# A change to a kernel

A Trainium2 kernel in raw Bass. Each change is traced through the code before it is run; then its result is given, and at the end why.

## The inputs

From the reference program:

~~~python
kernel_name = 'mk_gps_d2_gnn_r16_1d46fa'
~~~

The reference program's inputs, by name, type and shape:

~~~text
x: float32 [3125, 256]
src: int32 [100000]
dst: int32 [100000]
L0_gnn_W_ae: float32 [256, 512]
L0_gnn_b_ae: float32 [512]
L0_gnn_W1: float32 [512, 512]
L0_gnn_b1: float32 [512]
L0_gnn_W2: float32 [512, 256]
L0_gnn_b2: float32 [256]
L0_mix_Wq: float32 [256, 256]
L0_mix_Wkv: float32 [512, 256]
L0_mix_Wproj: float32 [256, 256]
L0_mix_bproj: float32 [256]
L0_ffn_W_gat: float32 [256, 16]
L0_ffn_att_src: float32 [4, 4]
L0_ffn_att_dst: float32 [4, 4]
L0_ffn_b_gat: float32 [16]
L0_ffn_ln_gamma: float32 [16]
L0_ffn_ln_beta: float32 [16]
L0_ffn_W1: float32 [4, 256, 512]
L0_ffn_b1: float32 [4, 512]
L0_ffn_W2: float32 [4, 512, 256]
L0_ffn_b2: float32 [4, 256]
L0_ffn_edge_index: int32 [2, 65536]
L1_gnn_W1: float32 [256, 256]
L1_gnn_W2: float32 [256, 256]
L1_mix_Wqkv: float32 [768, 256]
L1_mix_bqkv: float32 [768]
L1_mix_Wproj: float32 [256, 256]
L1_mix_bproj: float32 [256]
L1_mix_temperature: float32 [1, 8, 1, 1]
L1_ffn_Wr: float32 [256, 8]
L1_ffn_br: float32 [8]
L1_ffn_W1: float32 [8, 256, 256]
L1_ffn_b1: float32 [8, 256]
L1_ffn_g1: float32 [8, 256]
L1_ffn_be1: float32 [8, 256]
L1_ffn_m1: float32 [8, 256]
L1_ffn_v1: float32 [8, 256]
L1_ffn_W2: float32 [8, 256, 256]
L1_ffn_b2: float32 [8, 256]
L1_ffn_g2: float32 [8, 256]
L1_ffn_be2: float32 [8, 256]
L1_ffn_m2: float32 [8, 256]
L1_ffn_v2: float32 [8, 256]
L1_ffn_Wo: float32 [8, 256, 256]
L1_ffn_bo: float32 [8, 256]
~~~

## The kernel

This version passes the check below. Parts that the changes do not touch are left out, as marked.

~~~python
from contextlib import ExitStack, contextmanager
import concourse.bass as bass
from concourse import mybir
ALU = mybir.AluOpType
ACT = mybir.ActivationFunctionType
F32 = mybir.dt.float32
F32R = mybir.dt.float32r
BF16 = mybir.dt.bfloat16
FP16 = mybir.dt.float16
I32 = mybir.dt.int32
I16 = mybir.dt.int16
AX = mybir.AxisListType
RMAX = bass.bass_isa.ReduceOp.max
ds = bass.ds
N = 3125
C = 256
T = 25
P = N // T
G = 5
TG = T // G
NG = TG * P
HALVES = ((0, 313), (313, 312))
HID = 512
# ... lines 24 to 29 left out
HEADS = 8
DH = C // HEADS
# ... lines 32 to 40 left out
LISTROWS = ELIST // SLOTS + 125 + 1
# ... lines 42 to 44 left out
PIECE = 16
# ... lines 46 to 57 left out
HROW = 16
# ... lines 59 to 70 left out
def graph_kernel(nc, a, out):
    with ExitStack() as top:
        part_sems = []
        def sem(name):
            part_sems.append(nc.alloc_semaphore(name=name))
            return part_sems[-1]
# ... lines 77 to 84 left out
        ps = top.enter_context(nc.psum_tensor("ps", [128, 8, 512], F32))
# ... lines 86 to 100 left out
        dinv = keep("dinv", [P, T])
# ... lines 102 to 111 left out
        class Steps:
            def __init__(self, eng, finished):
                self.eng, self.sem, self.base, self.n = eng, finished, 0, 0
            def __call__(self, ins, by_itself=False):
                self.n += 1
                ins.then_inc(self.sem, 1)
                if by_itself:
                    alone(self.eng, self.sem, self.base + self.n)
                else:
                    self.eng.wait_ge(self.sem, self.base + self.n)
            def late(self, ins, behind):
                self.n += 1
                ins.then_inc(self.sem, 1)
                alone(self.eng, self.sem, self.base + self.n - behind)
            def settle(self):
                self.eng.wait_ge(self.sem, self.base + self.n)
            @contextmanager
            def loop(self, count, each):
                base, n = self.base, self.n
                with self.eng.Fori(0, count) as i:
                    self.base, self.n = i * each + (base + n), 0
                    yield i
                    assert self.n == each, self.n
                if isinstance(count, int):
                    self.base, self.n = base, n + count * each
                else:
                    self.base, self.n = count * each + (base + n), 0
# ... lines 139 to 141 left out
        def load_all(eng, loads, landed):
            for dst, src in loads:
                eng.dma_start(dst, src).then_inc(landed, 16)
            eng.wait_ge(landed, 16 * len(loads))
        def row(name):
            return a[name].rearrange("(a n) -> a n", a=1)
        def rows(name, n):
            return a[name].partition_broadcast(n)
        def column_chunks(name):
            return a[name].rearrange("(c p) -> p c", p=128)
        def weight(ap):
            return ap.rearrange("(c p) n -> p c n", p=128)
# ... lines 154 to 171 left out
        with ExitStack() as phase:
            def s(name, shape, dt=F32):
                return phase.enter_context(nc.sbuf_tensor(name, shape, dt))
# ... lines 175 to 181 left out
            with ExitStack() as prep, nc.Block() as block:
# ... lines 183 to 218 left out
                dve_step = sem("prep_dve")
# ... lines 220 to 231 left out
                rows_out = sem("prep_rows_out")
# ... lines 233 to 540 left out
        class FoldedWeights:
# ... lines 542 to 552 left out
            def load(self, sp):
                with nc.allow_non_contiguous_dma(reason="biases as columns"):
                    for dst, src in ((self.w_ae, weight(a["L0_gnn_W_ae"])), (self.b_ae, column_chunks("L0_gnn_b_ae")),
                                     (self.w1, weight(a["L0_gnn_W1"]))):
                        sp.dma_start(dst[:], src).then_inc(self.landed, 16)
# ... lines 558 to 585 left out
        with sorting, nc.Block() as block:
# ... lines 587 to 658 left out
            dve_step = sem("places_dve")
# ... lines 660 to 794 left out
            def _(act):
                folded.evict(act)
                with act.Fori(0, PIECES // 2) as two:
                    for i in range(2):
                        piece = two * 2 + i
                        alone(act, counted, piece + 3)
                        nc.scalar.activation(chunk_counts[:, 0:OWN, ds(piece * PIECE, PIECE)],
                                             ps[:, 4 + i, 0:PIECE * OWN].rearrange("p (c d) -> p d c", d=OWN),
                                             ACT.Copy).then_inc(counts_out, 1)
                for f in range(OWN // FIVE):
                    act.wait_ge(scanned, f + 1)
                    nc.scalar.activation(upto_hi[:, f * FIVE:(f + 1) * FIVE, :].rearrange("p d c -> p (d c)"),
                                         upto[f % 2][:], ACT.Copy).then_inc(hi_out, 1)
# ... lines 808 to 811 left out
                def make_slots(piece, i, four):
                    act.wait_ge(act_slots, piece * (PIECE // 2) + (PIECE + four * 2))
                    for k in range(2):
                        c = four * 4 + 2 * k + 1
                        nc.scalar.activation(slot_sq[:, k, :], row_iota[:, 0:SLOTS], ACT.Square, bias=slot_of[i][:, c:c + 1],
                                             scale=-1.0).then_inc(slots_squared, 1)
                    for k in range(2):
# ... lines 819 to 821 left out
                        nc.scalar.activation(slot_hot[:, c % RING, :], slot_sq[:, k, :], ACT.Relu,
                                             bias=code[:, ds(piece * PIECE + c, 1)],
                                             scale=neg_code[:, ds(piece * PIECE + c, 1)]).then_inc(act_slots, 1)
# ... lines 825 to 848 left out
                nc.scalar.activation(list_codes, psflat[:, 6 * 512:6 * 512 + LISTROWS], ACT.Copy).then_inc(codes_out, 1)
                act.wait_ge(list_back, 1)
                whole = LISTROWS // 128
                nc.scalar.activation(list_turned[:, 0:whole, :].rearrange("p r s -> p (r s)"), psflat[:, 0:whole * 128],
                                     ACT.Copy).then_inc(list_back_out, 1)
                nc.scalar.activation(list_turned[0:LISTROWS % 128, whole, :], psflat[0:LISTROWS % 128, whole * 128:whole * 128 + 128],
                                     ACT.Copy).then_inc(list_back_out, 1)
            @block.vector
            def _(dve):
# ... lines 858 to 924 left out
                def pick(piece, i):
# ... lines 926 to 932 left out
                    step(nc.vector.tensor_tensor(pos[i][:], pos[i][:], ps[:, 4 + i, PIECE * OWNX:PIECE * (OWNX + 1)],
                                                 ALU.subtract))
                    dve.sem_inc(pos_made, 1)
                    step(nc.vector.tensor_scalar(row_of[i][:], pos[i][:], -(SLOTS - 1) / 2, 1.0 / SLOTS, ALU.add, ALU.mult))
                    step(nc.vector.tensor_scalar(row_of[i][:], row_of[i][:], ROUND, ROUND, ALU.add, ALU.subtract))
# ... lines 938 to 955 left out
                with step.loop(PIECES // 2 - 1, 14) as two:
# ... lines 957 to 966 left out
                step(nc.vector.tensor_scalar(most[:], most[:], ROUND, ROUND, ALU.add, ALU.subtract))
# ... lines 968 to 971 left out
                whole = LISTROWS // 128
                step(nc.vector.tensor_copy(list_rows[:, 0:whole, :], list_turned[:, 0:whole, :].bitcast(I16)))
                step(nc.vector.tensor_copy(list_rows[0:LISTROWS % 128, whole, :],
                                           list_turned[0:LISTROWS % 128, whole, :].bitcast(I16)))
                dve.sem_inc(list_ready, 1)
        class Parts:
            def __init__(self, tag, stack, width=C):
# ... lines 979 to 984 stand in the diff
                step(nc.vector.tensor_copy(third(0), whole))
                step(nc.vector.tensor_tensor(left, whole, third(0), ALU.subtract))
                step(nc.vector.tensor_copy(third(1), left))
                return nc.vector.tensor_tensor(third(2), left, third(1), ALU.subtract)
            def write(self, step, j, t, rows):
                whole = self.whole[:, ds(t, 1), 0:C].rearrange("p t c -> p (t c)")
                step(nc.vector.tensor_scalar(whole, rows, dinv[:, ds(t, 1)], None, ALU.mult))
                return self.split(step, whole, self.left[:, j, :],
                                  lambda i: self.thirds[:, ds(t, 1), i, 0:C].rearrange("p t c -> p (t c)"))
            def write_scales(self, step):
                step(nc.vector.tensor_copy(self.whole[:, :, C], dinv[:]))
                step(self.split(step, self.whole[:, :, C], self.left[:, 0, 0:T], lambda i: self.thirds[:, :, i, C]))
        def layer_norm(tag, xnT, parts=None, spill=False, pool_program=None, load=None):
            with ExitStack() as phase, nc.Block() as block:
                def s(name, shape, dt=F32):
                    return phase.enter_context(nc.sbuf_tensor(f"{tag}_{name}", shape, dt))
# ... lines 1001 to 1007 left out
                if parts:
                    parts.buffers(tag, phase)
                spilled = sem(f"{tag}_spilled")
                dve_step = sem(f"{tag}_dve")
# ... lines 1012 to 1016 left out
                first_out = sem(f"{tag}_first_third")
                whole_out = sem(f"{tag}_whole")
                left_out = sem(f"{tag}_left")
                second_out = sem(f"{tag}_second_third")
                third_out = sem(f"{tag}_last_third")
                def scaled(t):
                    return parts.whole[:, t, 0:C]
                def third(i, t):
                    return parts.thirds[:, t, i, 0:C]
                @block.vector
                def _(dve):
                    step = Steps(dve, dve_step)
                    step(nc.vector.tensor_tensor(neg_mean[:], stats[:, :, 1], stats[:, :, 4], ALU.add))
                    step(nc.vector.tensor_tensor(diff[:], stats[:, :, 1], stats[:, :, 4], ALU.subtract))
# ... lines 1031 to 1037 left out
                    if parts and parts.width > C:
                        parts.write_scales(step)
                    for t in range(T + 2 if parts else 0):
                        if t < T:
                            dve.wait_ge(transposed, t + 1)
                            if t >= TG:
                                dve.wait_ge(whole_out, t - TG + 1)
                            nc.vector.tensor_scalar(xs[:, t % TG, :], xres[:, t, :], neg_mean[:, t:t + 1],
                                                    rstd[:, t:t + 1], ALU.add, ALU.mult).then_inc(xs_ready, 1)
                        if 1 <= t <= T:
                            b = t - 1
                            dve.wait_ge(first_out, b + 1)
                            if b >= TG:
                                dve.wait_ge(third_out, b - TG + 1)
                            nc.vector.scalar_tensor_tensor(parts.left[:, b % TG, :], xs[:, b % TG, :], dinv[:, b:b + 1],
                                                           third(0, b), ALU.mult, ALU.subtract).then_inc(left_out, 1)
                        if t >= 2:
                            b = t - 2
                            dve.wait_ge(left_out, b + 1)
                            dve.wait_ge(second_out, b + 1)
                            nc.vector.tensor_tensor(third(2, b), parts.left[:, b % TG, :], third(1, b),
                                                    ALU.subtract).then_inc(third_out, 1)
# ... lines 1060 to 1080 left out
                def _(act):
# ... lines 1082 to 1084 left out
                    for t in range(T + 1 if parts else 0):
                        if t < T:
                            act.wait_ge(xs_ready, t + 1)
                            nc.scalar.activation(third(0, t), xs[:, t % TG, :], ACT.Copy,
                                                 scale=dinv[:, t:t + 1]).then_inc(first_out, 1)
                            nc.scalar.activation(scaled(t), xs[:, t % TG, :], ACT.Copy,
                                                 scale=dinv[:, t:t + 1]).then_inc(whole_out, 1)
                        if t >= 1:
                            b = t - 1
                            act.wait_ge(left_out, b + 1)
                            nc.scalar.activation(third(1, b), parts.left[:, b % TG, :],
                                                 ACT.Copy).then_inc(second_out, 1)
                            act.wait_ge(transposed, b + (TG + 1))
                            nc.scalar.activation(xnT[:, :, b * P:(b + 1) * P],
                                                 ps[:, b % TG, 0:2 * P].rearrange("p (c n) -> p c n", c=2),
                                                 ACT.Copy).then_inc(copied, 1)
                    if not parts:
                        with act.Fori(0, G) as g:
                            for j in range(TG):
                                t = g * TG + j
                                alone(act, transposed, t + (TG + 1))
                                nc.scalar.activation(xnT[:, :, ds(t * P, P)],
                                                     ps[:, j, 0:2 * P].rearrange("p (c n) -> p c n", c=2),
                                                     ACT.Copy).then_inc(copied, 1)
# ... lines 1109 to 1121 left out
        class TilesAhead:
# ... lines 1123 to 1125 left out
            def load(self, sp):
                for t, b in enumerate(self.near):
                    sp.dma_start(b[:, 0:N], adjacency[t, :, :]).then_inc(self.landed[t], 16)
        def aggregate_feed(tag, phase, parts, ahead, given=()):
# ... lines 1130 to 1180 left out
        def aggregate_and_transpose(tag, parts, aggT, sT, ahead):
            width = C + 1
            with ExitStack() as phase, nc.Block() as block:
# ... lines 1184 to 1210 left out
                def _(act):
                    act.sem_inc(taken, TG)
                    with act.Fori(0, G) as g:
                        for j in range(TG):
                            t = g * TG + j
                            alone(act, summed, t + (TG + 1))
                            nc.scalar.activation(rowsb[:, j, 0:width], ps[0:P, j, 0:width], ACT.Copy,
                                                 scale=dinv[:, ds(t, 1)]).then_inc(taken, 1)
# ... lines 1219 to 1231 left out
        def aggregate_parts_and_transpose(tag, parts, aggT, ahead):
            with ExitStack() as phase, nc.Block() as block:
                sync, begin, tensor, pad, summed, taken = aggregate_feed(tag, phase, parts, ahead)
# ... lines 1235 to 1257 left out
                def _(dve):
# ... lines 1259 to 1261 left out
                    with dve.Fori(0, G) as g:
                        for j in range(TG):
                            t = g * TG + j
                            dve.wait_ge(summed, t + (TG + 1))
                            nc.vector.tensor_scalar(rowsb[:, j, :], ps[0:P, j, 0:C], dinv[:, ds(t, 1)], None,
# ... lines 1267 to 1269 left out
                                                  ps[:, 5 + j % 3, 0:2 * P].rearrange("p (c n) -> p c n", c=2)
                                                  ).then_inc(copied, 1)
        with ExitStack() as layer:
            aggT = layer.enter_context(nc.sbuf_tensor("aggT0", [128, 2, N], F32))
            spare = layer.enter_context(nc.sbuf_tensor("spare0", [128, WIDE], F32))
            sT = spare[0:1, 0:N]
# ... lines 1276 to 1305 stand in the diff
                        pe.wait_ge(landed, 32)
                        with pe.Fori(0, G) as g:
                            piece = 0
                            for first, n in HALVES:
                                for m in range(4):
                                    pe.wait_ge(piece_out, g * 8 + (piece + 1))
                                    o = ps[:, piece % 2, 0:n]
                                    cols = slice(m * 128, (m + 1) * 128)
                                    for c in range(2):
                                        nc.tensor.matmul(o, folded.w[:, c, cols], aggT[:, c, ds(g * NG + first, n)],
                                                         start=(c == 0), stop=False)
# ... lines 1317 to 1324 stand in the diff
                                                            w2[:, c, :], start=(c == 0), stop=(c == 3))
                                last.then_inc(rows_done, 1)
                    @block.scalar
                    def _(act):
                        act.wait_ge(landed, 32)
                        act.sem_inc(piece_out, 2)
                        with act.Fori(0, G) as g:
                            piece = 0
                            for first, n in HALVES:
                                for m in range(4):
                                    act.wait_ge(piece_done, g * 8 + (piece + 1))
# ... lines 1336 to 1350 stand in the diff
                    b2 = phase.enter_context(nc.sbuf_tensor("gcn_b2", [P, C], F32))
                    pre = phase.enter_context(nc.sbuf_tensor("gcn_pre", [P, TG, C], F32))
                    sig = phase.enter_context(nc.sbuf_tensor("gcn_sig", [P, TG, C], F32))
                    b2_landed = sem("gcn_b2_landed")
                    xn_landed = sem("xn0_landed")
                    sig_ready = sem("gcn_sig_ready")
                    added = sem("gcn_added")
# ... lines 1358 to 1362 left out
                    def _(dve):
# ... lines 1364 to 1366 left out
                        with dve.Fori(0, G) as g:
                            for j in range(TG):
                                t = g * TG + j
                                dve.wait_ge(summed, t + (TG + 1))
                                nc.vector.scalar_tensor_tensor(pre[:, j, :], ps[0:P, j, 0:C], dinv[:, ds(t, 1)], b2[:],
# ... lines 1372 to 1376 left out
                    def _(act):
                        act.dma_start(b2[:], rows("L0_gnn_b2", P)).then_inc(b2_landed, 16)
# ... lines 1379 to 1387 left out
            with ExitStack() as mix:
# ... lines 1389 to 1391 left out
                with ExitStack() as phase, nc.Block() as block:
                    def s(name, shape, dt=F32):
                        return phase.enter_context(nc.sbuf_tensor(name, shape, dt))
# ... lines 1395 to 1462 left out
                    def _(act):
                        act.wait_ge(masked, 7)
                        for t in range(T):
                            j = t % TG
                            act.wait_ge(kv_done, t + 1)
                            nc.scalar.activation(kneg[:, j, :], ps[0:P, 2 + t % 4, 0:C], ACT.Relu,
                                                 scale=-1.0).then_inc(k_neg_out, 1)
                            nc.scalar.activation(vx[:, j, :, 0:128],
                                                 ps[0:P, 2 + t % 4, C:2 * C].rearrange("p (a n) -> p a n", a=2),
                                                 ACT.Copy).then_inc(kv_out, 1)
                            act.wait_ge(k_neg_out, t + 1)
                            nc.scalar.activation(kex[:, j, :], kneg[:, j, :], ACT.Exp, scale=-1.0).then_inc(kv_out, 1)
                            for piece in q_after[t]:
                                n = Q_PIECES[piece][1]
                                act.wait_ge(q_done, piece + 1)
                                nc.scalar.activation(neg[:, piece % 4, 0:n], ps[:, piece % 2, 0:n], ACT.Relu,
                                                     scale=-1.0).then_inc(q_neg_out, 1)
                                act.wait_ge(q_neg_out, piece + 1)
                                nc.scalar.activation(ex[:, piece % 4, 0:n], neg[:, piece % 4, 0:n], ACT.Exp,
                                                     scale=-1.0).then_inc(q_exp_out, 1)
# ... lines 1483 to 1500 left out
                with ExitStack() as phase, nc.Block() as block:
                    def s(name, shape, dt=F32):
                        return phase.enter_context(nc.sbuf_tensor(name, shape, dt))
# ... lines 1504 to 1509 left out
                    dve_step = sem("proj0_dve")
# ... lines 1511 to 1514 left out
                    rows_done = sem("proj0_rows")
                    biased = sem("proj0_biased")
                    rows_out = sem("proj0_rows_out")
# ... lines 1518 to 1528 left out
                    def _(pe):
                        for i in range(T + 4):
# ... lines 1531 to 1548 left out
                            if t >= 0:
# ... lines 1550 to 1552 left out
                                if t >= 4:
                                    pe.wait_ge(rows_out, t - 3)
# ... lines 1555 to 1557 left out
                                last.then_inc(rows_done, 1)
                    @block.scalar
                    def _(act):
                        for t in range(T):
                            act.wait_ge(turned, t + 1)
                            if t >= TG:
                                act.wait_ge(rows_done, t - TG + 1)
                            nc.scalar.activation(attT[:, t % TG, :, :].rearrange("p c n -> p (c n)"),
                                                 ps[:, 2 + t % 2, 0:2 * P], ACT.Copy).then_inc(attT_out, 1)
                    @block.vector
                    def _(dve):
                        step = Steps(dve, dve_step)
                        for i in range(T + 6):
# ... lines 1571 to 1583 left out
                            if 0 <= t < T:
                                dve.wait_ge(biased, t // TG + 1)
                                dve.wait_ge(rows_done, t + 1)
                                nc.vector.tensor_tensor(xres[:, t, :], ps[0:P, 4 + t % 4, 0:C], xres[:, t, :],
                                                        ALU.add).then_inc(rows_out, 1)
                            t = i - 6
                            if t >= 0:
                                dve.wait_ge(rows_out, t + 1)
# ... lines 1592 to 1595 left out
        with ExitStack() as layer:
            xnT = layer.enter_context(nc.sbuf_tensor("xnT1", [128, 2, N], F32))
            layer_norm("ln1", xnT)
            first_w1 = layer.enter_context(nc.sbuf_tensor("ew1_0", [128, 2, HID], F32))
            first_w2 = layer.enter_context(nc.sbuf_tensor("ew2_0", [128, 4, C], F32))
# ... lines 1601 to 1603 left out
            def load_expert(sp, e, w1, w2):
                sp.dma_start(w1[:], weight(a["L0_ffn_W1"][e, :, :])).then_inc(w_landed[e % 2], 16)
                sp.dma_start(w2[:], weight(a["L0_ffn_W2"][e, :, :])).then_inc(w_landed[e % 2], 16)
            table_thirds = layer.enter_context(nc.sbuf_tensor("table_thirds", [P, 3, TIERS, HROW, MIDS], BF16))
            with ExitStack() as phase, nc.Block() as block:
                def s(name, shape, dt=F32):
                    return phase.enter_context(nc.sbuf_tensor(name, shape, dt))
# ... lines 1611 to 1615 left out
                left = s("table_left", [P, T, HROW])
                landed = sem("gat_landed")
                piece_done = sem("gat_piece")
                piece_out = sem("gat_piece_out")
                turned = sem("gat_turned")
                turned_out = sem("gat_turned_out")
                dve_step = sem("gat_dve")
# ... lines 1623 to 1693 left out
            with ExitStack() as routed:
                sums_got = routed.enter_context(nc.sbuf_tensor("sums_got", [128, OWN, ACCS], F32))
                with ExitStack() as phase, nc.Block() as block:
                    def s(name, shape, dt=F32):
                        return phase.enter_context(nc.sbuf_tensor(name, shape, dt))
# ... lines 1699 to 1774 left out
                    rows_out = sem("exp0_rows_out")
# ... lines 1776 to 1804 left out
                    dve_step = sem("att_dve")
# ... lines 1806 to 2089 left out
                    w1 = [first_w1, s("ew1_1", [128, 2, HID])]
                    w2 = [first_w2, s("ew2_1", [128, 4, C])]
                    b1 = s("eb1", [128, EXPERTS0, 4])
# ... lines 2093 to 2098 left out
                    piece_out = sem("exp0_piece_out")
                    rows_done = sem("exp0_rows")
                    rows_stored = [sem(f"exp0_stored{j}") for j in range(TG)]
                    @block.sync
                    def _(sp):
                        def load(e):
                            load_expert(sp, e, w1[e % 2], w2[e % 2])
                        with nc.allow_non_contiguous_dma(reason="biases as columns"):
                            sp.dma_start(b2, a["L0_ffn_b2"].rearrange("e c -> (e c)").partition_broadcast(3)
                                         ).then_inc(b2_landed, 16)
                            sp.dma_start(b1[:], a["L0_ffn_b1"].rearrange("e (c p) -> p e c", p=128)).then_inc(b1_landed, 16)
# ... lines 2110 to 2161 left out
                    def _(pe):
                        def piece_of(e, i, g, piece):
                            first, n = HALVES[piece // 4]
                            m = piece % 4
                            pe.wait_ge(piece_out, (g + e * G) * 8 + (piece + 1))
# ... lines 2167 to 2170 left out
                        def row_of(e, i, g, j):
                            run = g + e * G
                            if j == 0:
                                pe.wait_ge(piece_out, run * 8 + 10)
# ... lines 2175 to 2181 left out
                            last.then_inc(rows_done, 1)
# ... lines 2183 to 2243 left out
                    def _(act):
# ... lines 2245 to 2248 left out
                        act.sem_inc(piece_out, 2)
                        act.sem_inc(rows_out, TG)
# ... lines 2251 to 2253 left out
                        def expert(e, start, stop, after_piece=None, after_row=None):
                            with act.Fori(start, stop) as g:
                                piece = 0
                                for first, n in HALVES:
                                    for m in range(4):
                                        alone(act, piece_done, g * 8 + (e * (8 * G) + piece + 1))
                                        nc.scalar.activation(hT[:, m, first:first + n], ps[:, piece % 2, 0:n], ACT.Gelu,
                                                             bias=b1[:, e:e + 1, m]).then_inc(piece_out, 1)
# ... lines 2262 to 2264 left out
                                for j in range(TG):
# ... lines 2266 to 2272 left out
                                    alone(act, rows_done, g * TG + (e * T + j + 1))
                                    nc.scalar.activation(y, ps[0:P, Y_BANK[j], 0:C], ACT.Copy).then_inc(rows_out, 1)
                        def keep_key(b):
                            alone(act, key_back, b + 2)
                            alone(act, key_stored, b * 16 + 16)
                            nc.scalar.activation(key_turned[:], ps[0:TURNED, 7, 0:128], ACT.Copy).then_inc(key_out, 1)
# ... lines 2279 to 2300 left out
                        def gate_steps(rows):
                            if rows == 0:
                                act.wait_ge(var_ready, 1)
                                nc.scalar.activation(gstd, gvar, ACT.Sqrt).then_inc(std_ready, 1)
                            if rows == 3:
                                act.wait_ge(marks_ready, 1)
                                nc.scalar.activation(odds, odds, ACT.Exp).then_inc(odds_ready, 1)
                        act.wait_ge(picks_over, 1)
                        expert(3, 0, 3)
                        expert(3, 3, 4, after_row=gate_steps)
                        expert(3, 4, G)
        end_part()
        with ExitStack() as layer:
            scaled = ExitStack()
# ... lines 2315 to 2323 stand in the diff
                with ExitStack() as phase, nc.Block() as block:
# ... lines 2325 to 2342 stand in the diff
                        pe.wait_ge(landed, 32)
                        with pe.Fori(0, G) as g:
                            piece = 0
                            for first, n in HALVES:
                                for m in range(2):
                                    pe.wait_ge(piece_out, g * 4 + (piece + 1))
                                    for c in range(2):
                                        last = nc.tensor.matmul(ps[:, piece % 2, 0:n], w1[:, c, m * 128:(m + 1) * 128],
                                                                aggT[:, c, ds(g * NG + first, n)],
# ... lines 2352 to 2359 stand in the diff
                                                            start=(c == 0), stop=(c == 1))
                                last.then_inc(rows_done, 1)
                    @block.scalar
                    def _(act):
                        act.sem_inc(piece_out, 2)
                        with act.Fori(0, G) as g:
                            piece = 0
                            for first, n in HALVES:
                                for m in range(2):
                                    act.wait_ge(piece_done, g * 4 + (piece + 1))
# ... lines 2370 to 2384 stand in the diff
                @block.tensor
                def _(pe):
                    tensor(pe, begin(pe))
                @block.vector
                def _(dve):
                    pad(dve)
                    dve.sem_inc(taken, TG)
                    with dve.Fori(0, G) as g:
                        for j in range(TG):
# ... lines 2394 to 2396 left out
                            nc.vector.scalar_tensor_tensor(x_t, ps[0:P, j, 0:C], dinv[:, ds(t, 1)], x_t,
                                                           ALU.mult, ALU.add).then_inc(taken, 1)
            scaled.close()
            u = layer.enter_context(nc.sbuf_tensor("u1", [P, T, C], F32))
            xnT = layer.enter_context(nc.sbuf_tensor("xnT2_again", [128, 2, N], F32))
            with ExitStack() as mix:
# ... lines 2403 to 2422 left out
                AHEAD_TILES = 5
                EARLY_TILES = 4
                SPLIT_TILES = 5
                thirds = m("q_thirds", [P, AHEAD_TILES, HEADS, 3, DH], BF16)
# ... lines 2427 to 2432 left out
                def split(step, t, signal, done):
                    at = t % AHEAD_TILES
                    q_t = u[:, t, 0:C].rearrange("p (h d) -> p h d", h=HEADS)
                    step(nc.gpsimd.tensor_copy(thirds[:, at, :, 0, :], q_t))
                    step(nc.gpsimd.tensor_tensor(less[:], q_t, thirds[:, at, :, 0, :], ALU.subtract))
                    step(nc.gpsimd.tensor_copy(thirds[:, at, :, 1, :], less[:]))
                    nc.gpsimd.tensor_tensor(half_rows[:, at, :, :], q_t[:, :, 0:HALF], q_t[:, :, HALF:DH],
                                            ALU.mult).then_inc(signal, 1)
                    nc.gpsimd.tensor_tensor(thirds[:, at, :, 2, :], less[:], thirds[:, at, :, 1, :],
                                            ALU.subtract).then_inc(signal, 1)
# ... lines 2443 to 2471 left out
                with ExitStack() as phase, nc.Block() as block:
                    def s(name, shape, dt=F32):
                        return phase.enter_context(nc.sbuf_tensor(name, shape, dt))
# ... lines 2475 to 2509 left out
                    dve_step = sem("mix1_dve")
# ... lines 2511 to 2585 left out
                    def _(pe):
# ... lines 2587 to 2607 left out
                        for t in range(T):
# ... lines 2609 to 2613 left out
                            parts = ((4 + t % 2 * 2, slice(0, 2 * C)), (5 + t % 2 * 2, slice(2 * C, 3 * C)))
# ... lines 2615 to 2648 left out
                    def _(act):
# ... lines 2650 to 2668 left out
                        for quad in range(2):
                            act.wait_ge(kv_turned, 1 + quad)
                            nc.scalar.activation(w_main[:, quad, 0, :], ps[:, 4 + quad, 0:128], ACT.Copy,
                                                 scale=factors[:, 0:1])
# ... lines 2673 to 2740 left out
                    def s(name, shape, dt=F32):
                        return phase.enter_context(nc.sbuf_tensor(name, shape, dt))
# ... lines 2743 to 2984 left out
                with ExitStack() as phase, nc.Block() as block:
                    def s(name, shape, dt=F32):
                        return phase.enter_context(nc.sbuf_tensor(name, shape, dt))
# ... lines 2988 to 2990 left out
                    rows_done = sem("proj1_rows")
                    biased = sem("proj1_biased")
                    rows_out = sem("proj1_rows_out")
# ... lines 2994 to 3025 left out
        with ExitStack() as layer:
            xnT = layer.enter_context(nc.sbuf_tensor("xnT3", [128, 2, N], F32))
            shares = layer.enter_context(nc.sbuf_tensor("shares", [P, T, EXPERTS1], F32))
            norm_scale = layer.enter_context(nc.sbuf_tensor("norm_scale", [128, 2, EXPERTS1, 2], F32))
# ... lines 3030 to 3049 left out
            with ExitStack() as phase, nc.Block() as block:
                def s(name, shape, dt=F32):
                    return phase.enter_context(nc.sbuf_tensor(name, shape, dt))
# ... lines 3053 to 3060 left out
                piece_out = sem("router_piece_out")
                turned = sem("router_turned")
                turned_out = sem("router_turned_out")
                dve_step = sem("router_dve")
# ... lines 3065 to 3131 left out
            with ExitStack() as phase, nc.Block() as block:
                def s(name, shape, dt=F32):
                    return phase.enter_context(nc.sbuf_tensor(name, shape, dt))
                w1, w2, wo = ([first, s(f"{n}_1", [128, 2, C])] for n, first in zip(("f1", "f2", "fo"), f_first))
# ... lines 3136 to 3141 left out
                piece_out = sem("exp1_piece_out")
                rows_done = sem("exp1_rows")
                rows_out = sem("exp1_rows_out")
                @block.sync
                def _(sp):
                    def load(i, e):
                        for buf, name in ((w1, "W1"), (w2, "W2"), (wo, "Wo")):
                            sp.dma_start(buf[i][:], a[f"L1_ffn_{name}"][e, :, :].rearrange("e (c p) n -> p (e c) n", p=128)
                                         ).then_inc(w_landed[i], 16)
# ... lines 3151 to 3257 left out
~~~

## The check

Each version is built for the chip and then run in the instruction-level simulator with its race detector on. The run must end, and the outputs must be finite and agree with the reference within bounds. A version can fail by a data race, a semaphore race, a deadlock, NaN or inf, wrong values, a read of memory that it has not written, or a refusal by the build. The simulator fills memory that was never written with NaN and refuses most reads of bytes that still belong to an earlier tile.

## Change 1, to the kernel above

~~~diff
--- before.py
+++ after.py
@@ -979,6 +979,10 @@
                 self.width = width
                 self.whole = stack.enter_context(nc.sbuf_tensor(f"{tag}_u", [P, T, width], F32))
                 self.thirds = stack.enter_context(nc.sbuf_tensor(f"{tag}_u_thirds", [P, T, 3, width], BF16))
+            def third(self, i, t):
+                return self.thirds[:, ds(t, 1), i, 0:C].rearrange("p t c -> p (t c)")
+            def rows(self, t):
+                return self.whole[:, ds(t, 1), 0:C].rearrange("p t c -> p (t c)")
             def buffers(self, tag, stack):
                 self.left = stack.enter_context(nc.sbuf_tensor(f"{tag}_u_left", [P, TG, C], F32))
             def split(self, step, whole, left, third):
@@ -1276,30 +1280,36 @@
             with ExitStack() as conv:
                 near = [conv.enter_context(nc.sbuf_tensor(f"near0_{b}", [128, WIDE], F32)) for b in range(2)]
                 ahead_a, ahead_b = TilesAhead("agg0a", near), TilesAhead("agg0b", near)
+                b1 = conv.enter_context(nc.sbuf_tensor("gcn_b1", [128, 4], F32))
+                w2 = conv.enter_context(nc.sbuf_tensor("gcn_w2", [128, 4, C], F32))
+                landed = sem("mlp0_landed")
+                def load_ahead(sp):
+                    ahead_a.load(sp)
+                    with nc.allow_non_contiguous_dma(reason="biases as columns"):
+                        sp.dma_start(b1[:], column_chunks("L0_gnn_b1")).then_inc(landed, 16)
+                    sp.dma_start(w2[:], weight(a["L0_gnn_W2"])).then_inc(landed, 16)
                 with ExitStack() as first:
                     parts = Parts("agg0", first, C + 1)
                     with ExitStack() as norm:
                         layer_norm("ln0", norm.enter_context(nc.sbuf_tensor("xnT0", [128, 2, N], F32)), parts=parts,
-                                   spill=True, load=ahead_a.load)
+                                   spill=True, load=load_ahead)
                     aggregate_and_transpose("agg0a", parts, aggT, sT, ahead_a)
                 parts = Parts("gcn", conv)
                 with ExitStack() as phase, nc.Block() as block:
                     def s(name, shape, dt=F32):
                         return phase.enter_context(nc.sbuf_tensor(name, shape, dt))
                     parts.buffers("mlp0", phase)
-                    b1 = s("gcn_b1", [128, 4])
-                    w2 = s("gcn_w2", [128, 4, C])
                     h1T = s("h1T", [128, 4, NG])
-                    landed = sem("mlp0_landed")
                     piece_done = sem("mlp0_piece")
                     piece_out = sem("mlp0_piece_out")
                     rows_done = sem("mlp0_rows")
                     rows_out = sem("mlp0_rows_out")
-                    dve_step = sem("mlp0_dve")
+                    first_out = sem("mlp0_first_third")
+                    left_out = sem("mlp0_left")
+                    second_out = sem("mlp0_second_third")
+                    third_out = sem("mlp0_last_third")
                     @block.sync
                     def _(sp):
-                        with nc.allow_non_contiguous_dma(reason="biases as columns"):
-                            load_all(sp, ((b1[:], column_chunks("L0_gnn_b1")), (w2[:], weight(a["L0_gnn_W2"]))), landed)
                         ahead_b.load(sp)
                     @block.tensor
                     def _(pe):
@@ -1317,8 +1327,8 @@
                                     nc.tensor.matmul(o, folded.b[0:1, cols], sT[0:1, ds(g * NG + first, n)],
                                                      start=False, stop=True).then_inc(piece_done, 1)
                                     piece += 1
-                            pe.wait_ge(piece_out, g * 8 + 10)
                             for j in range(TG):
+                                pe.wait_ge(piece_out, g * 8 + (6 if (j + 1) * P <= HALVES[0][1] else 10))
                                 pe.wait_ge(rows_out, g * TG + (j + 1))
                                 for c in range(4):
                                     last = nc.tensor.matmul(ps[0:P, 2 + j, 0:C], h1T[:, c, j * P:(j + 1) * P],
@@ -1336,15 +1346,36 @@
                                     nc.scalar.activation(h1T[:, m, first:first + n], ps[:, piece % 2, 0:n], ACT.Sigmoid,
                                                          bias=b1[:, m:m + 1]).then_inc(piece_out, 1)
                                     piece += 1
+                            for j in range(TG + 1):
+                                t = g * TG + j
+                                if j < TG:
+                                    act.wait_ge(rows_out, t + (TG + 1))
+                                    nc.scalar.activation(parts.third(0, t), parts.rows(t), ACT.Copy).then_inc(first_out, 1)
+                                if j > 0:
+                                    act.wait_ge(left_out, t)
+                                    nc.scalar.activation(parts.third(1, t - 1), parts.left[:, j - 1, :],
+                                                         ACT.Copy).then_inc(second_out, 1)
                     @block.vector
                     def _(dve):
                         dve.sem_inc(rows_out, TG)
-                        step = Steps(dve, dve_step)
-                        with step.loop(G, 4 * TG) as g:
-                            for j in range(TG):
+                        with dve.Fori(0, G) as g:
+                            for j in range(TG + 2):
                                 t = g * TG + j
-                                dve.wait_ge(rows_done, t + 1)
-                                parts.write(step, j, t, ps[0:P, 2 + j, 0:C]).then_inc(rows_out, 1)
+                                if j < TG:
+                                    dve.wait_ge(rows_done, t + 1)
+                                    nc.vector.tensor_scalar(parts.rows(t), ps[0:P, 2 + j, 0:C], dinv[:, ds(t, 1)], None,
+                                                            ALU.mult).then_inc(rows_out, 1)
+                                if 1 <= j <= TG:
+                                    dve.wait_ge(rows_out, t + TG)
+                                    dve.wait_ge(first_out, t)
+                                    nc.vector.tensor_tensor(parts.left[:, j - 1, :], parts.rows(t - 1), parts.third(0, t - 1),
+                                                            ALU.subtract).then_inc(left_out, 1)
+                                if j >= 2:
+                                    dve.wait_ge(left_out, t - 1)
+                                    dve.wait_ge(second_out, t - 1)
+                                    nc.vector.tensor_tensor(parts.third(2, t - 2), parts.left[:, j - 2, :],
+                                                            parts.third(1, t - 2), ALU.subtract).then_inc(third_out, 1)
+                        dve.wait_ge(third_out, T)
                 xnT = aggT
                 with ExitStack() as phase, nc.Block() as block:
                     sync, begin, tensor, pad, summed, taken = aggregate_feed("agg0b", phase, parts, ahead_b, [spare])
@@ -2315,9 +2346,16 @@
             near = [scaled.enter_context(nc.sbuf_tensor(f"near1_{b}", [128, WIDE], F32)) for b in range(2)]
             ahead_a, ahead_b = TilesAhead("agg1a", near), TilesAhead("agg1b", near)
             parts = Parts("gnn1", scaled)
+            w1 = scaled.enter_context(nc.sbuf_tensor("gnn1_w1", [128, 2, C], F32))
+            w2 = scaled.enter_context(nc.sbuf_tensor("gnn1_w2", [128, 2, C], F32))
+            landed = sem("mlp1_landed")
+            def load_ahead(sp):
+                ahead_a.load(sp)
+                sp.dma_start(w1[:], weight(a["L1_gnn_W1"])).then_inc(landed, 16)
+                sp.dma_start(w2[:], weight(a["L1_gnn_W2"])).then_inc(landed, 16)
             with ExitStack() as norm:
                 layer_norm("ln2", norm.enter_context(nc.sbuf_tensor("xnT2", [128, 2, N], F32)), parts=parts, spill=True,
-                           load=ahead_a.load)
+                           load=load_ahead)
             with ExitStack() as conv:
                 aggT = conv.enter_context(nc.sbuf_tensor("aggT1", [128, 2, N], F32))
                 aggregate_parts_and_transpose("agg1a", parts, aggT, ahead_a)
@@ -2325,18 +2363,17 @@
                     def s(name, shape, dt=F32):
                         return phase.enter_context(nc.sbuf_tensor(name, shape, dt))
                     parts.buffers("mlp1", phase)
-                    w1 = s("gnn1_w1", [128, 2, C])
-                    w2 = s("gnn1_w2", [128, 2, C])
                     hT = s("gnn1_hT", [128, 2, NG])
-                    landed = sem("mlp1_landed")
-                    dve_step = sem("mlp1_dve")
+                    first_out = sem("mlp1_first_third")
+                    left_out = sem("mlp1_left")
+                    second_out = sem("mlp1_second_third")
+                    third_out = sem("mlp1_last_third")
                     piece_done = sem("mlp1_piece")
                     piece_out = sem("mlp1_piece_out")
                     rows_done = sem("mlp1_rows")
                     rows_out = sem("mlp1_rows_out")
                     @block.sync
                     def _(sp):
-                        load_all(sp, ((w1[:], weight(a["L1_gnn_W1"])), (w2[:], weight(a["L1_gnn_W2"]))), landed)
                         ahead_b.load(sp)
                     @block.tensor
                     def _(pe):
@@ -2352,8 +2389,8 @@
                                                                 start=(c == 0), stop=(c == 1))
                                     last.then_inc(piece_done, 1)
                                     piece += 1
-                            pe.wait_ge(piece_out, g * 4 + 6)
                             for j in range(TG):
+                                pe.wait_ge(piece_out, g * 4 + (4 if (j + 1) * P <= HALVES[0][1] else 6))
                                 pe.wait_ge(rows_out, g * TG + (j + 1))
                                 for c in range(2):
                                     last = nc.tensor.matmul(ps[0:P, 2 + j, 0:C], hT[:, c, j * P:(j + 1) * P], w2[:, c, :],
@@ -2370,15 +2407,36 @@
                                     nc.scalar.activation(hT[:, m, first:first + n], ps[:, piece % 2, 0:n],
                                                          ACT.Relu).then_inc(piece_out, 1)
                                     piece += 1
+                            for j in range(TG + 1):
+                                t = g * TG + j
+                                if j < TG:
+                                    act.wait_ge(rows_out, t + (TG + 1))
+                                    nc.scalar.activation(parts.third(0, t), parts.rows(t), ACT.Copy).then_inc(first_out, 1)
+                                if j > 0:
+                                    act.wait_ge(left_out, t)
+                                    nc.scalar.activation(parts.third(1, t - 1), parts.left[:, j - 1, :],
+                                                         ACT.Copy).then_inc(second_out, 1)
                     @block.vector
                     def _(dve):
                         dve.sem_inc(rows_out, TG)
-                        step = Steps(dve, dve_step)
-                        with step.loop(G, 4 * TG) as g:
-                            for j in range(TG):
+                        with dve.Fori(0, G) as g:
+                            for j in range(TG + 2):
                                 t = g * TG + j
-                                dve.wait_ge(rows_done, t + 1)
-                                parts.write(step, j, t, ps[0:P, 2 + j, 0:C]).then_inc(rows_out, 1)
+                                if j < TG:
+                                    dve.wait_ge(rows_done, t + 1)
+                                    nc.vector.tensor_scalar(parts.rows(t), ps[0:P, 2 + j, 0:C], dinv[:, ds(t, 1)], None,
+                                                            ALU.mult).then_inc(rows_out, 1)
+                                if 1 <= j <= TG:
+                                    dve.wait_ge(rows_out, t + TG)
+                                    dve.wait_ge(first_out, t)
+                                    nc.vector.tensor_tensor(parts.left[:, j - 1, :], parts.rows(t - 1), parts.third(0, t - 1),
+                                                            ALU.subtract).then_inc(left_out, 1)
+                                if j >= 2:
+                                    dve.wait_ge(left_out, t - 1)
+                                    dve.wait_ge(second_out, t - 1)
+                                    nc.vector.tensor_tensor(parts.third(2, t - 2), parts.left[:, j - 2, :],
+                                                            parts.third(1, t - 2), ALU.subtract).then_inc(third_out, 1)
+                        dve.wait_ge(third_out, T)
             with ExitStack() as phase, nc.Block() as block:
                 sync, begin, tensor, pad, summed, taken = aggregate_feed("agg1b", phase, parts, ahead_b)
                 block.sync(sync)
~~~

### Trace

1. The diff, in order.
- `Parts` gains `third(i, t)` and `rows(t)`: views of `thirds` and `whole`.
- Layer 0: `b1` [128,4] and `w2` [128,4,256] move from the MLP phase to `conv`. `landed` moves too, and `load_ahead` issues both DMAs inside `layer_norm`.
- mlp0 semaphores: `dve_step` goes; `first_out`, `left_out`, `second_out`, `third_out` come. The sync block loses `load_all`.
- mlp0 PE: the single wait at 10 becomes a per-row wait at 6 or 10.
- mlp0 ACT: copies into `third(0)` and `third(1)` after the pieces. DVE: three staggered operations per tile, then a wait for `third_out` at T.
- Layer 1: the same, with `w1` and `w2` of [128,2,256] on `scaled`, and thresholds 4 and 6.

2. Weight loading. Who writes `b1` and `w2` before their first read? `load_ahead` issues two DMAs, each `.then_inc(landed, 16)`. In mlp0 both PE and ACT keep `wait_ge(landed, 32)`, so the full total is required. In mlp1 only PE reads `w1` and `w2`, and it keeps `pe.wait_ge(landed, 32)`. `ahead_a` has its own semaphores, so nothing else increments `landed`. The removed `load_all` took only the SP wait with it, and no other engine leaned on that. The buffers live on `conv` and `scaled`, which stay open through layer_norm and aggregation, so a DMA in flight over a block end lands in bytes nobody else owns. The Python names are rebound only after the `layer_norm` call. The site where `load` is called is left out; it already served `ahead_a.load` once.

3. PE row waits in mlp0. Does row j read columns of `h1T` that are not written? P = 125, so (j+1)*P is 125, 250, 375, 500, 625. Against 313, rows 0 and 1 take 6 and rows 2, 3, 4 take 10. `piece_out` starts at 2. At g=0, value 6 means pieces 0-3, which is all four m over columns 0..312; row 1 reads up to 249. Value 10 means all eight pieces. At g=4 the thresholds are 38 and 42, and the end total is 2+40 = 42. Layer 1 has four pieces per group: 4 is two pieces (both m of the first half), 6 is four, and at g=4 the last is 22 = 2+20. Coverage holds.

4. Does the weaker wait open a PSUM or `h1T` hazard? Pieces use banks 0 and 1, rows use banks 2..6, so ACT may drain piece 7 while rows 0 and 1 go into banks 2 and 3. Piece 0 of group 1 waits for 9, pieces 0..6 drained, bank 0 free; piece 1 waits for 10. ACT overwrites `h1T` in group g+1 only after that group's `piece_done`; the Trainium skill's TensorE page says matmuls start and complete in program order, so the row matmuls of g have finished reading by then.

5. `rows_out` arithmetic. It starts at 5, and tile t's `tensor_scalar` brings it to 6+t. ACT waits for `t + (TG + 1)` = t+6 before reading `rows(t)`: exact. DVE at j waits for `t + TG`, which is tile t-1: exact. PE waits for `g * TG + (j + 1)`: at t=7 that is 8, tiles 0..2 drained, and bank 4 was last used by tile 2. At t=24 it is 25, tiles 0..19. The increment now sits on the `tensor_scalar` itself, the only reader of the bank.

6. The split chain, g=0.
- DVE j=0: rows(0). ACT j=0: third0(0), `first_out`=1.
- DVE j=1: rows(1), then `first_out`>=1, left(0), `left_out`=1. ACT j=1: third0(1), `left_out`>=1, third1(0), `second_out`=1.
- DVE j=2: rows(2), `first_out`>=2, left(1), then `left_out`>=1 and `second_out`>=1, third2(0).
- DVE j=5: no rows; waits for `rows_out`>=10 and `first_out`>=5, left(4); waits for 4 and 4, third2(3).
- DVE j=6: waits for `left_out`>=5 and `second_out`>=5, third2(4). ACT j=5: `left_out`>=5, third1(4).
In the middle trip g=2, j=1, t=11: `first_out`>=11 covers tile 10, and left(10) goes to slot 0. Last, g=4, j=6, t=26: waits for 25 and 25, third2(24). Indices never pass 24. Every read is behind its writer's completion.

7. Is there a cycle? ACT's third1(t-1) needs left(t-1), which needs third0(t-1), issued one ACT trip earlier. DVE's third2(t-2) needs third1(t-2), which needs left(t-2), issued earlier. DVE's rows need PE, and PE rows 2..4 need pieces 4..7, which ACT issues before its split loop. PE's rows of g need DVE tiles of g-1, already done. ACT enters group g+1 after third1 of tile 4, which needs nothing of g+1. The chain always advances.

8. Reuse of `left`. `layer_norm` has `dve.wait_ge(third_out, b - TG + 1)` before overwriting; the new loop has no such wait. Can left(5) at g=1 overwrite slot 0 while a reader is active? The ACT reader is third1(0); DVE already waited for `second_out`>=5 at j=6. The DVE reader is third2(0), issued at j=2; at j=4 DVE waits for `left_out`>=3, the completion of left(2), issued at j=3 behind it. For slot 4, third2(4) is issued last in g=0, and the overwrite is left(9) at g=1, j=5. Before that, at g=1, DVE waits for `rows_out`>=11, the completion of rows(5), issued after third2(4). For slot 3, third2(3) also precedes rows(5). The Trainium skill gives VectorE's queue as strict FIFO, so a later completion covers an earlier read. All five slots are closed.

9. Phase end. `dve.wait_ge(third_out, T)` closes the last write; third2(24) had waited for `second_out`=25, and earlier waits covered `first_out` and `rows_out`. ACT's writes and reads are therefore finished before `left` and `h1T` are freed. The next aggregation reads `thirds` complete.

10. Operand legality and values. ACT reads fp32 SBUF and writes bf16 SBUF; only `tensor_scalar` reads PSUM. The sequence copy, subtract, copy, subtract is the same arithmetic as `split`. The mlp `tensor_scalar` keeps `dinv[:, ds(t, 1)]`. Partition starts are all 0. Each new semaphore has one incrementing engine.

11. Space. `w2` adds 4096 bytes and `b1` 16 bytes before padding, now also during ln0 and both layer 0 aggregations; layer 1 adds 4096 bytes. ln0 is crowded: aggT 25000, parts 25700+38550, xnT 25000, two near buffers, spare, xres and more. WIDE, the feed buffers and the folded weights are left out, so the total cannot be formed.

12. Weighing. No fault follows from the printed lines. The riskiest new access is DVE's overwrite of `left` without the `third_out` wait; it is closed by `rows_out`>=11 (slots 3 and 4) and by `left_out` waits on later instructions (the lower slots). What remains is the unformed space total in ln0 and agg0. The forecast is a pass.

Verdict before the run: it passes the check (chance of passing: 83 in 100).

### Result

The version passed the check. It also gave the right result on a Trainium2 chip.

## Why change 1 passed

A near version failed with a data race:

~~~text
PsumBankConflict: PSUM bank conflict (core 0): DVE READ(ps) and the earlier Activation READ(ps) both use PSUM bank 2, partitions 0-31, and nothing orders them: the earlier instruction is Activation instruction #1546 and engine DVE is only synchronized with Activation instructions through #1543.
Prior Instruction I-6682 : ACT Activation out=[dt.bfloat16@gcn_u_thirds_set:R[Activation_tmp_6680][[19200, 125], [1, 256]]] in=[dt.float32@ps_set+1024:[[4096, 125], [1, 256]], 0, dt.float32@dinv_set:R[Activation_tmp_6674][[25, 125], [1, 1]], 0] func=ActivationFunctionType.Copy  update:S[mlp0_first_third]++1
[cut]
~~~

From that version to this one (the hunks that bear on the fault; 2 others are left out):

~~~diff
--- before.py
+++ after.py
@@ -982,4 +982,6 @@
             def third(self, i, t):
                 return self.thirds[:, ds(t, 1), i, 0:C].rearrange("p t c -> p (t c)")
+            def rows(self, t):
+                return self.whole[:, ds(t, 1), 0:C].rearrange("p t c -> p (t c)")
             def buffers(self, tag, stack):
                 self.left = stack.enter_context(nc.sbuf_tensor(f"{tag}_u_left", [P, TG, C], F32))
@@ -1349,7 +1350,6 @@
                                 t = g * TG + j
                                 if j < TG:
-                                    act.wait_ge(rows_done, t + 1)
-                                    nc.scalar.activation(parts.third(0, t), ps[0:P, 2 + j, 0:C], ACT.Copy,
-                                                         scale=dinv[:, ds(t, 1)]).then_inc(first_out, 1)
+                                    act.wait_ge(rows_out, t + (TG + 1))
+                                    nc.scalar.activation(parts.third(0, t), parts.rows(t), ACT.Copy).then_inc(first_out, 1)
                                 if j > 0:
                                     act.wait_ge(left_out, t)
@@ -1360,22 +1360,20 @@
                         dve.sem_inc(rows_out, TG)
                         with dve.Fori(0, G) as g:
-                            for j in range(TG + 1):
+                            for j in range(TG + 2):
                                 t = g * TG + j
                                 if j < TG:
                                     dve.wait_ge(rows_done, t + 1)
-                                    nc.vector.tensor_scalar(parts.whole[:, ds(t, 1), 0:C].rearrange("p t c -> p (t c)"),
-                                                            ps[0:P, 2 + j, 0:C], dinv[:, ds(t, 1)], None,
-                                                            ALU.mult).then_inc(whole_out, 1)
-                                    dve.wait_ge(whole_out, t + 1)
-                                    dve.wait_ge(first_out, t + 1)
-                                    nc.vector.tensor_tensor(parts.left[:, j, :],
-                                                            parts.whole[:, ds(t, 1), 0:C].rearrange("p t c -> p (t c)"),
-                                                            parts.third(0, t), ALU.subtract).then_inc(left_out, 1)
-                                    dve.sem_inc(rows_out, 1)
-                                if j > 0:
-                                    dve.wait_ge(left_out, t)
-                                    dve.wait_ge(second_out, t)
-                                    nc.vector.tensor_tensor(parts.third(2, t - 1), parts.left[:, j - 1, :],
-                                                            parts.third(1, t - 1), ALU.subtract).then_inc(third_out, 1)
+                                    nc.vector.tensor_scalar(parts.rows(t), ps[0:P, 2 + j, 0:C], dinv[:, ds(t, 1)], None,
+                                                            ALU.mult).then_inc(rows_out, 1)
+                                if 1 <= j <= TG:
+                                    dve.wait_ge(rows_out, t + TG)
+                                    dve.wait_ge(first_out, t)
+                                    nc.vector.tensor_tensor(parts.left[:, j - 1, :], parts.rows(t - 1), parts.third(0, t - 1),
+                                                            ALU.subtract).then_inc(left_out, 1)
+                                if j >= 2:
+                                    dve.wait_ge(left_out, t - 1)
+                                    dve.wait_ge(second_out, t - 1)
+                                    nc.vector.tensor_tensor(parts.third(2, t - 2), parts.left[:, j - 2, :],
+                                                            parts.third(1, t - 2), ALU.subtract).then_inc(third_out, 1)
                         dve.wait_ge(third_out, T)
                 xnT = aggT
@@ -2414,7 +2411,6 @@
                                 t = g * TG + j
                                 if j < TG:
-                                    act.wait_ge(rows_done, t + 1)
-                                    nc.scalar.activation(parts.third(0, t), ps[0:P, 2 + j, 0:C], ACT.Copy,
-                                                         scale=dinv[:, ds(t, 1)]).then_inc(first_out, 1)
+                                    act.wait_ge(rows_out, t + (TG + 1))
+                                    nc.scalar.activation(parts.third(0, t), parts.rows(t), ACT.Copy).then_inc(first_out, 1)
                                 if j > 0:
                                     act.wait_ge(left_out, t)
@@ -2425,22 +2421,20 @@
                         dve.sem_inc(rows_out, TG)
                         with dve.Fori(0, G) as g:
-                            for j in range(TG + 1):
+                            for j in range(TG + 2):
                                 t = g * TG + j
                                 if j < TG:
                                     dve.wait_ge(rows_done, t + 1)
-                                    nc.vector.tensor_scalar(parts.whole[:, ds(t, 1), 0:C].rearrange("p t c -> p (t c)"),
-                                                            ps[0:P, 2 + j, 0:C], dinv[:, ds(t, 1)], None,
-                                                            ALU.mult).then_inc(whole_out, 1)
-                                    dve.wait_ge(whole_out, t + 1)
-                                    dve.wait_ge(first_out, t + 1)
-                                    nc.vector.tensor_tensor(parts.left[:, j, :],
-                                                            parts.whole[:, ds(t, 1), 0:C].rearrange("p t c -> p (t c)"),
-                                                            parts.third(0, t), ALU.subtract).then_inc(left_out, 1)
-                                    dve.sem_inc(rows_out, 1)
-                                if j > 0:
-                                    dve.wait_ge(left_out, t)
-                                    dve.wait_ge(second_out, t)
-                                    nc.vector.tensor_tensor(parts.third(2, t - 1), parts.left[:, j - 1, :],
-                                                            parts.third(1, t - 1), ALU.subtract).then_inc(third_out, 1)
+                                    nc.vector.tensor_scalar(parts.rows(t), ps[0:P, 2 + j, 0:C], dinv[:, ds(t, 1)], None,
+                                                            ALU.mult).then_inc(rows_out, 1)
+                                if 1 <= j <= TG:
+                                    dve.wait_ge(rows_out, t + TG)
+                                    dve.wait_ge(first_out, t)
+                                    nc.vector.tensor_tensor(parts.left[:, j - 1, :], parts.rows(t - 1), parts.third(0, t - 1),
+                                                            ALU.subtract).then_inc(left_out, 1)
+                                if j >= 2:
+                                    dve.wait_ge(left_out, t - 1)
+                                    dve.wait_ge(second_out, t - 1)
+                                    nc.vector.tensor_tensor(parts.third(2, t - 2), parts.left[:, j - 2, :],
+                                                            parts.third(1, t - 2), ALU.subtract).then_inc(third_out, 1)
                         dve.wait_ge(third_out, T)
             with ExitStack() as phase, nc.Block() as block:
~~~

The easiest place to break is the PSUM row bank. After `rows_done`, tile t must become both the fp32 `whole` row and its first bf16 third. In this version `nc.vector.tensor_scalar(parts.rows(t), ps[0:P, 2 + j, 0:C], ...)` is the only reader of banks 2 to 6 in the phase. ScalarE waits `act.wait_ge(rows_out, t + (TG + 1))` and copies `parts.rows(t)` from SBUF.

The near version made ScalarE read `ps[0:P, 2 + j, 0:C]` too. Both engines waited only for `rows_done` at t + 1. VectorE waited for `first_out` only after issuing its own read. The message shows it: the earlier Activation reads `ps_set+1024`, which is bank 2, so j = 0, with `update:S[mlp0_first_third]++1`. The VectorE instruction is cut from the message; it is likely the `tensor_scalar`.

The deciding rule is in the message and in the Trainium skill's PSUM page: two engines may not access one bank and quadrant at once, two reads included.

PE reuse is also safe, because `rows_out` now rises on the read's completion. The split chain waits on `first_out`, `left_out` and `second_out` before each read. Layer 1 has the same lines; the near version's layer 1 fault is not run.

The trace in hindsight. The forecast was right. Step 5 decided it: ScalarE waits for t+6 before reading `rows(t)`, and the `tensor_scalar` is "the only reader of the bank". Step 8's recount of `left` reuse also holds: `rows_out`>=11 covers rows(5), issued behind third2(4). Step 12 ranked the `left` overwrite as the riskiest access; the near run points instead at the bank that step 5 closed in a phrase. Step 2 left the call site of `load` open, and step 11 left the space total open because of left-out lines. The pass settles that the kernel builds, fits and gets its weights.

To carry over. When the splitting of a matmul result is spread over ScalarE and VectorE, check that both do not read the same PSUM bank and quadrant behind only the matmul's semaphore. A second reader must be ordered against the first, or read an SBUF copy after that copy's completion.
